# A change to a kernel

A Trainium2 kernel in Tile for eight cores. Each change is traced through the code before it is run; then its result is given, and at the end why.

## The reference

~~~python
import numpy as np
import jax
import jax.numpy as jnp
def _softmax(x, axis=-1):
    return jax.nn.softmax(x, axis=axis)
def _gelu(x):
    return jax.nn.gelu(x, approximate=True)
def _silu(x):
    return jax.nn.silu(x)
def _sigmoid(x):
    return jax.nn.sigmoid(x)
def _layernorm(x, axis=-1, eps=1e-05):
    m = jnp.mean(x, axis=axis, keepdims=True)
    v = jnp.var(x, axis=axis, keepdims=True)
    return (x - m) / jnp.sqrt(v + eps)
def _scatter_add(tgt, idx, src, axis=0):
    return tgt.at[idx].add(src)
def _segment_sum(src, seg, n):
    return jax.ops.segment_sum(src, seg, n)
kernel_name = 'mk_sandwich_d1_jaxref_r8_c86aa6'
def setup_float32(seed: int=0):
    np.random.seed(seed)
    _w = jnp.asarray
    def _L0_attn_setup():
        import jax, jax.numpy as jnp
        import numpy as np
        NUM_HEADS = 16
        EPS = 1e-05
        key = jax.random.key(0)
        k1, k2, k3 = jax.random.split(key, 3)
        b, n, d = (2, 256, 128)
        x = jax.random.normal(k1, (b, n, d), dtype=jnp.float32)
        wqkv = jax.random.normal(k2, (d, 3 * d), dtype=jnp.float32) * (1.0 / np.sqrt(d))
        wo = jax.random.normal(k3, (d, d), dtype=jnp.float32) * (1.0 / np.sqrt(d))
        return {'x': x, 'wqkv': wqkv, 'wo': wo}
    _L0_attn_in = _L0_attn_setup()
    def _L0_ffn_setup():
        import jax, jax.numpy as jnp
        import numpy as np
        L, E, H, F, K = (4, 4, 128, 512, 2)
        B, S = (4, 256)
        EPS = 1e-05
        def _moe_layer(x, rw, rb, g, b, w1, b1, w2, b2):
            logits = jnp.einsum('bsh,he->bse', x, rw) + rb
            probs = jax.nn.softmax(logits, axis=-1)
            vals, idx = jax.lax.top_k(probs, K)
            vals = vals / vals.sum(axis=-1, keepdims=True)
            mu = x.mean(axis=-1, keepdims=True)
            xc = x - mu
            xhat = xc * jax.lax.rsqrt((xc * xc).mean(axis=-1, keepdims=True) + EPS)
            xe = xhat[None] * g[:, None, None, :] + b[:, None, None, :]
            h = jax.nn.gelu(jnp.einsum('ebsh,ehf->ebsf', xe, w1) + b1[:, None, None, :], approximate=False)
            y = jnp.einsum('ebsf,efh->ebsh', h, w2) + b2[:, None, None, :]
            expert_out = x[None] + y
            comb = jnp.einsum('bsk,bske->bse', vals, jax.nn.one_hot(idx, E, dtype=x.dtype))
            return jnp.einsum('bse,ebsh->bsh', comb, expert_out)
        key = jax.random.key(0)
        ks = jax.random.split(key, 4)
        return {'hidden_states': jax.random.normal(ks[0], (B, S, H), jnp.float32), 'router_w': 0.02 * jax.random.normal(ks[1], (L, H, E), jnp.float32), 'router_b': jnp.zeros((L, E), jnp.float32), 'ln_g': jnp.ones((L, E, H), jnp.float32), 'ln_b': jnp.zeros((L, E, H), jnp.float32), 'w1': 0.02 * jax.random.normal(ks[2], (L, E, H, F), jnp.float32), 'b1': jnp.zeros((L, E, F), jnp.float32), 'w2': 0.02 * jax.random.normal(ks[3], (L, E, F, H), jnp.float32), 'b2': jnp.zeros((L, E, H), jnp.float32)}
    _L0_ffn_in = _L0_ffn_setup()
    _d = {'L0_attn_x': _L0_attn_in['x'], 'L0_attn_wqkv': _L0_attn_in['wqkv'], 'L0_attn_wo': _L0_attn_in['wo'], 'L0_ffn_router_w': _L0_ffn_in['router_w'], 'L0_ffn_router_b': _L0_ffn_in['router_b'], 'L0_ffn_ln_g': _L0_ffn_in['ln_g'], 'L0_ffn_ln_b': _L0_ffn_in['ln_b'], 'L0_ffn_w1': _L0_ffn_in['w1'], 'L0_ffn_b1': _L0_ffn_in['b1'], 'L0_ffn_w2': _L0_ffn_in['w2'], 'L0_ffn_b2': _L0_ffn_in['b2']}
    _x0 = _d['L0_attn_x']
    _d['L0_attn_x'] = jax.random.normal(jax.random.fold_in(jax.random.key(0), 1), (32, 256, 128), dtype=_x0.dtype)
    del _x0
    return _d
def reference_float32(L0_attn_x, L0_attn_wqkv, L0_attn_wo, L0_ffn_router_w, L0_ffn_router_b, L0_ffn_ln_g, L0_ffn_ln_b, L0_ffn_w1, L0_ffn_b1, L0_ffn_w2, L0_ffn_b2):
    def _L0_attn_ref(x, wqkv, wo):
        import jax, jax.numpy as jnp
        import numpy as np
        NUM_HEADS = 16
        EPS = 1e-05
        b, n, d = x.shape
        h = NUM_HEADS
        hd = d // h
        qkv = x @ wqkv
        q, k, v = jnp.split(qkv, 3, axis=-1)
        q = jax.nn.relu(q)
        k = jax.nn.relu(k)
        split_heads = lambda t: t.reshape(b, n, h, hd).transpose(0, 2, 1, 3)
        q, k, v = (split_heads(q), split_heads(k), split_heads(v))
        kv = jnp.cumsum(k[..., :, None] * v[..., None, :], axis=2)
        num = jnp.einsum('bhnd,bhnde->bhne', q, kv)
        k_sum = jnp.cumsum(k, axis=2)
        den = jnp.einsum('bhnd,bhnd->bhn', q, k_sum)[..., None] + EPS
        y = num / den
        y = y.transpose(0, 2, 1, 3).reshape(b, n, d)
        return y @ wo
    def _L0_ffn_ref(hidden_states, router_w, router_b, ln_g, ln_b, w1, b1, w2, b2):
        import jax, jax.numpy as jnp
        import numpy as np
        L, E, H, F, K = (4, 4, 128, 512, 2)
        B, S = (4, 256)
        EPS = 1e-05
        def _moe_layer(x, rw, rb, g, b, w1, b1, w2, b2):
            logits = jnp.einsum('bsh,he->bse', x, rw) + rb
            probs = jax.nn.softmax(logits, axis=-1)
            vals, idx = jax.lax.top_k(probs, K)
            vals = vals / vals.sum(axis=-1, keepdims=True)
            mu = x.mean(axis=-1, keepdims=True)
            xc = x - mu
            xhat = xc * jax.lax.rsqrt((xc * xc).mean(axis=-1, keepdims=True) + EPS)
            xe = xhat[None] * g[:, None, None, :] + b[:, None, None, :]
            h = jax.nn.gelu(jnp.einsum('ebsh,ehf->ebsf', xe, w1) + b1[:, None, None, :], approximate=False)
            y = jnp.einsum('ebsf,efh->ebsh', h, w2) + b2[:, None, None, :]
            expert_out = x[None] + y
            comb = jnp.einsum('bsk,bske->bse', vals, jax.nn.one_hot(idx, E, dtype=x.dtype))
            return jnp.einsum('bse,ebsh->bsh', comb, expert_out)
        x = hidden_states
        for l in range(L):
            x = _moe_layer(x, router_w[l], router_b[l], ln_g[l], ln_b[l], w1[l], b1[l], w2[l], b2[l])
        return x
    x = L0_attn_x
    x = x + _layernorm(_L0_attn_ref(_layernorm(x, axis=-1), L0_attn_wqkv, L0_attn_wo), axis=-1)
    x = x + _layernorm(_L0_ffn_ref(_layernorm(x, axis=-1), L0_ffn_router_w, L0_ffn_router_b, L0_ffn_ln_g, L0_ffn_ln_b, L0_ffn_w1, L0_ffn_b1, L0_ffn_w2, L0_ffn_b2), axis=-1)
    return x
_drawn_inputs = setup_float32
def setup_float32(seed=0):
    import zlib
    import numpy as np
    out = dict(_drawn_inputs(seed))
    spreads = {'L0_ffn_router_b': (0.0, 0.1),
     'L0_ffn_ln_g': (1.0, 0.6),
     'L0_ffn_ln_b': (0.0, 0.8),
     'L0_ffn_b1': (0.0, 0.535),
     'L0_ffn_b2': (0.0, 0.1)}
    factors = {}
    for name, (base, spread) in spreads.items():
        noise = np.random.default_rng([zlib.crc32(name.encode()), seed]).standard_normal(out[name].shape)
        drawn = base * np.exp(spread * noise) if base else spread * noise
        out[name] = jnp.asarray(drawn.astype(out[name].dtype))
    for name, factor in factors.items():
        out[name] = (out[name] * factor).astype(out[name].dtype)
    return out
def setup_inputs():
    return {k: jnp.asarray(v).astype(jnp.bfloat16) for k, v in setup_float32(0).items()}
def reference(**inputs):
    out = reference_float32(**{k: v.astype(jnp.float32) for k, v in inputs.items()})
    return jax.tree.map(lambda v: v.astype(jnp.bfloat16), out)
~~~

## The kernel

This version passes the check below. Parts that the changes do not touch are left out, as marked.

~~~python
import numpy as np
import ml_dtypes
import concourse.bass as bass
import concourse.tile as tile
from concourse import mybir
F32 = mybir.dt.float32
BF16 = mybir.dt.bfloat16
OP = mybir.AluOpType
AF = mybir.ActivationFunctionType
AX = mybir.AxisListType.X
EPS = 1e-5
L, E, H, F = 4, 4, 128, 512
P = 128
def input_shard_spec():
    c8 = ("core_a", "core_b", "hbm")
    return {
        "L0_attn_x": (c8, None, None),
        "L0_ffn_w1": (("core_a", "core_b"), "hbm", None, None),
        "L0_ffn_b1": (("core_a", "core_b"), "hbm", None),
        "L0_ffn_ln_g": (("core_a", "core_b"), "hbm", None),
        "L0_ffn_ln_b": (("core_a", "core_b"), "hbm", None),
    }
def _consts():
# ... lines 24 to 32 stand in the diff
            thr[:, e * 4 + f] = -1e-37 if f < e else 0.0
    thr[:, 16:20] = np.arange(4)[None, :] == (m // 8) % 4
    return ident.astype(ml_dtypes.bfloat16), cat.astype(ml_dtypes.bfloat16), thr
class Graph:
    LAT = {"PE": 200, "ACT": 175, "DVE": 150, "POOL": 130, "DMA": 0, "NET": 1350}
    SELF = {"PE": 0, "ACT": 100, "DVE": 125, "POOL": 100, "DMA": 0, "NET": 1350}
    POOLS = {"big": 2, "m": 2, "y": 2, "hT": 4, "u": 3, "uT": 3, "sT": 4, "sb2": 2}
# ... lines 40 to 43 left out
    def add(self, eng, dur, fn, r=(), w=(), alloc=None, at=0):
# ... lines 45 to 60 left out
        if eng == "PE":
            pe = dur if isinstance(dur, tuple) else (0, dur, 0)
            dur = pe[0] / 1.95 + pe[1]
        alloc = [] if alloc is None else alloc if isinstance(alloc, list) else [alloc]
        for al in alloc:
# ... lines 66 to 69 left out
        self.ops.append(dict(k=k, eng=eng, dur=dur, fn=fn, deps=deps, alloc=alloc, at=at, pe=pe,
# ... lines 71 to 73 left out
    def pe_run(self, st, pe):
        cols, fixed, cnt = pe
# ... lines 76 to 106 left out
    def order(self, key=None):
# ... lines 108 to 138 left out
        while done < n:
# ... lines 140 to 175 left out
            for t in o["toks"]:
                users[t] -= 1
                nxt = "PE" if self.allocs[t][0] in ("big", "m", "y") else "DVE"
# ... lines 179 to 189 left out
def build(g, env):
    V = env
    def one(name, shape, dt=F32):
        return ("m", name, shape, dt)
    def big(name, shape):
        return ("big", name, shape, F32)
    def yy(name, shape):
        return ("y", name, shape, F32)
    def sb(tag, name, shape, dt=BF16):
        return (tag, name, shape, dt)
    def load(tok, at):
        g.add("DMA", 0, None, w=[tok], at=at)
    for tok, at in (
        ("xnat0", 2850), ("ident", 2950), ("wqkv", 3650), ("cat", 3800), ("xnat1", 5000),
        ("gb", 5200), ("w1r", 6600), ("wo", 6200), ("b1bc", 6000), ("xres", 7000), ("rw", 8000),
        ("thr", 4200), ("rb", 8000), ("w2_0", 10000), ("w2_1", 24000), ("w2_2", 24000),
        ("w2_3", 24000), ("b2p", 20000),
# ... lines 207 to 213 stand in the diff
    def warm(k, at, n_):
        def f():
            for _ in range(n_):
                V.nc.tensor.matmul(V["warm%d" % k][:], V.ones[:], V.wrm[:], start=True, stop=True)
        g.add("PE", (512 * n_, 0, 512 * n_), f, r=["ones", "wrm"], w=["warm%d" % k],
              alloc=one("warm%d" % k, [P, 512]), at=at)
    g.add("DVE", 455, lambda: V.nc.vector.memset(V.wrm[:], 0.0), w=["wrm"], at=150)
    for k, (at, n_) in enumerate(WARM):
        warm(k, at, n_)
    def f():
        V.nc.tensor.matmul(V["pcw"][:], V.ones[:], V.wqkv[:], start=True, stop=True)
    g.add("PE", (384, 0, 384), f, r=["ones", "wqkv"], w=["pcw"], alloc=one("pcw", [P, 384]))
    def f():
        V.nc.vector.scalar_tensor_tensor(
            V.wc[:], V["pcw"][:], -1.0 / 128.0, V.wqkv[:], OP.mult, OP.add
        )
    g.add("DVE", 470, f, r=["pcw", "wqkv"], w=["wkv"])
    def f():
        V.nc.vector.tensor_reduce(V.wos[:], V.wo[:], AX, OP.add)
    g.add("DVE", 202, f, r=["wo"], w=["wos"])
    def f():
        V.nc.vector.tensor_scalar(V.wos[:], V.wos[:], -1.0 / 128.0, None, OP.mult)
    g.add("DVE", 69, f, r=["wos"], w=["wos"])
    def f():
        V.nc.vector.tensor_scalar(V.woc[:], V.wo[:], V.wos[:], None, OP.add)
    g.add("DVE", 163, f, r=["wos", "wo"], w=["woc"])
    def bn(name, src, n, rtoks, d=202):
        for t in range(n):
            def f(t=t):
                if t == 0:
                    V[name + "st"] = V.sp.tile([P, n, 6], F32, name="st", tag="st%d" % n)
                    V[name] = V.sp.tile([P, n, 2], F32, name="mv", tag="mv%d" % n)
                V.nc.vector.bn_stats(V[name + "st"][:, t, :], src(t))
            g.add("DVE", d, f, r=[rtoks[t]] + ([name + "s0"] if t else []), w=[name + "s%d" % t])
        for t in range(n):
            def f(t=t):
                V.nc.vector.bn_aggr(V[name][:, t, :], V[name + "st"][:, t, :])
            g.add("DVE", 75, f, r=[name + "s%d" % t], w=[name + ".%d" % t])
    def rstd(name, n):
        def f():
            V[name + "ve"] = V.sp.tile([P, n], F32, name="ve", tag="ve%d" % n)
            V.nc.gpsimd.tensor_scalar(V[name + "ve"][:], V[name][:, :, 1], 1.0, EPS, OP.mult, OP.add)
        g.add("POOL", 153, f, r=[name + ".%d" % t for t in range(n)], w=[name + "ve"])
        def f():
            V[name + "r"] = V.sp.tile([P, n], F32, name="rstd", tag="rs%d" % n)
            V.nc.gpsimd.tensor_tensor(V[name + "r"][:], V[name + "ve"][:], V.mhalf[:, 0:n], OP.pow)
        g.add("POOL", 983 if n == 4 else 664, f, r=[name + "ve", "mhalf"], w=[name + "r"])
    def attn_prep(a):
        h = "%d" % a
        def f():
            for t in range(4):
                V.nc.tensor.transpose(V["tp" + h][:, t, :], V.xnat[:, 4 * a + t, :], V.ident[:])
        g.add("PE", (512, 0, 512), f, r=["xnat" + h, "ident"], w=["tp" + h], alloc=one("tp" + h, [P, 4, P], BF16))
        def f():
            V.nc.scalar.activation(V.xT[a][:], V["tp" + h][:], AF.Copy)
# ... lines 269 to 271 left out
        def f():
            V.nc.gpsimd.tensor_copy(
                V.v1[a][:, :, :, 8], V["sa" + h + "r"][:].unsqueeze(2).to_broadcast([P, 4, 16])
            )
        g.add("POOL", 283, f, r=["sa" + h + "r"], w=["v18" + h])
        def f():
            V.nc.vector.reciprocal(V.r2[a][:], V["sa" + h + "ve"][:])
        g.add("DVE", 94, f, r=["sa" + h + "ve"], w=["r2" + h])
        def f():
            V.nc.vector.scalar_tensor_tensor(
                V.se[a][:], V["sa" + h + "ve"][:], EPS, V["sa" + h + "r"][:], OP.mult, OP.mult
            )
# ... lines 284 to 287 left out
        def f():
            V.nc.tensor.matmul(V["pk" + h][:, 0], V.wc[:, 128:256], xs(), start=True, stop=True)
            V.nc.tensor.matmul(V["pk" + h][:, 1], V.wc[:, 0:128], xs(), start=True, stop=True)
        g.add("PE", (1024, 0, 1024), f, r=["xT" + h, "wkv"], w=["pk" + h], alloc=big("pk" + h, [P, 2, 512]))
        if na < 4:
            def f():
                V.nc.tensor.matmul(V["pq" + h][:, 0], V.wc[:, 0:128], xs(), start=True, stop=True)
            g.add("PE", (512, 0, 512), f, r=["xT" + h, "wkv"], w=["pq" + h], alloc=one("pq" + h, [P, 1, 512]))
        def f():
            V.nc.scalar.activation(
                V.kT[a][:].rearrange("p t n -> p (t n)"), V["pk" + h][:, 0], AF.Relu
            )
        g.add("ACT", 478, f, r=["pk" + h], w=["kT" + h])
        for j in range(na):
            def f(j=j):
                V.nc.scalar.activation(
                    V.qz[a][:, j].rearrange("p t n -> p (t n)"), V["pk" + h][:, 1], AF.Relu,
# ... lines 305 to 307 left out
        if na < 4:
            def f():
                V.nc.vector.scalar_tensor_tensor(
                    V.qz[a][:, 2:4].rearrange("p j t n -> p j (t n)"),
                    V["pq" + h][:].to_broadcast([P, 2, 512]), 0.0,
                    V.thr[:, 18:20].unsqueeze(2).to_broadcast([P, 2, 512]), OP.max, OP.mult,
                )
            g.add("DVE", 1135, f, r=["pq" + h, "thr"], w=["qz2" + h, "qz3" + h])
        def f():
            V.nc.scalar.activation(V.qp[a][:].rearrange("p t n -> p (t n)"), V["pk" + h][:, 1], AF.Relu)
        g.add("ACT", 478, f, r=["pk" + h], w=["qp" + h])
        for t in range(4):
            nm = "pv%d%s" % (t, h)
            def f(t=t, nm=nm):
                V.nc.tensor.matmul(V[nm][:], V.xT[a][:, t, :], V.wc[:, 128:384], start=True, stop=True)
            g.add("PE", (256, 0, 256), f, r=["xT" + h, "wkv"], w=[nm], alloc=one(nm, [P, 256]))
            def f(t=t, nm=nm):
                V.nc.scalar.activation(V.ktok[a][:, t, :], V[nm][:, 0:128], AF.Relu)
            g.add("ACT", 158, f, r=[nm], w=["kt%d%s" % (t, h)])
            def f(t=t, nm=nm):
                V.nc.scalar.activation(
                    V.v1[a][:, t, :, 0:8], V[nm][:, 128:256].rearrange("p (h d) -> p h d", d=8),
                    AF.Copy, scale=V.r2[a][:, t : t + 1],
                )
            g.add("ACT", 251, f, r=[nm, "r2" + h, "v18" + h], w=["v%d%s" % (t, h)])
    def attn_batch(a, b):
        h = "%d" % a
        bk = "%d%s" % (b, h)
        qt = ["qz%d%s" % (j, h) for j in range(4)] + ["kT" + h]
# ... lines 337 to 343 stand in the diff
                            p0, n0 = 32 * (2 * half + k), 64 * c
                            V.nc.tensor.matmul(
# ... lines 346 to 400 stand in the diff
        bb = 2 * a + b
        def f():
            V["den" + bk] = V.sp.tile([P, 2, 16], F32, name="den")
            V.nc.vector.tensor_tensor(
                V["den" + bk][:], V["py" + bk][:, :, :, 8],
                V.se[a][:, 2 * b : 2 * b + 2].unsqueeze(2).to_broadcast([P, 2, 16]), OP.add,
            )
        g.add("DVE", 102, f, r=["py" + bk, "se" + h], w=["den" + bk])
        def f():
            V.nc.vector.reciprocal(V["den" + bk][:], V["den" + bk][:])
        g.add("DVE", 269, f, r=["den" + bk], w=["den" + bk])
        def f():
            V.nc.vector.tensor_tensor(
                V.yn[bb][:].rearrange("p t (h d) -> p (t h) d", d=8),
                V["py" + bk][:].rearrange("p t h e -> p (t h) e")[:, :, 0:8],
                V["den" + bk][:].rearrange("p t h -> p (t h)").unsqueeze(2).to_broadcast([P, 32, 8]),
                OP.mult,
            )
        g.add("DVE", 335, f, r=["py" + bk, "den" + bk], w=["yn" + bk])
        def f():
            for i in range(2):
                V.nc.tensor.transpose(V["yTp" + bk][:, i, :], V.yn[bb][:, i, :], V.ident[:])
        g.add("PE", (256, 0, 256), f, r=["yn" + bk, "ident"], w=["yTp" + bk], alloc=one("yTp" + bk, [P, 2, P], BF16))
        def f():
            V.nc.scalar.activation(V.yT[bb][:], V["yTp" + bk][:].rearrange("p t n -> p (t n)"), AF.Copy)
        g.add("ACT", 264, f, r=["yTp" + bk], w=["yT" + bk])
        def f():
            yTs = V.yT[bb][:].rearrange("p (n s) -> p s n", s=2)
            for s in range(2):
                V.nc.tensor.matmul(V["po" + bk][:, s, :], yTs[:, s, :], V.woc[:], start=True, stop=True)
        g.add("PE", (256, 109, 256), f, r=["yT" + bk, "woc"], w=["po" + bk], alloc=one("po" + bk, [P, 2, H]))
        bn("so" + bk, lambda t: V["po" + bk][:, t, :], 2, ["po" + bk] * 2, 198)
        rstd("so" + bk, 2)
        for s in range(2):
            def f(s=s):
                V.nc.vector.scalar_tensor_tensor(
                    V.x1[:, 2 * bb + s, :], V["po" + bk][:, s, :], V["so" + bk + "r"][:, s : s + 1],
                    V.xres[:, bb, s, :], OP.mult, OP.add,
                )
            g.add("DVE", 263, f, r=["po" + bk, "so" + bk + "r", "xres"], w=["x1_%d" % (2 * bb + s)])
# ... lines 441 to 475 stand in the diff
        for s in range(2):
            def f(s=s):
                V.nc.gpsimd.tensor_scalar(
# ... lines 479 to 485 stand in the diff
        g.add("PE", 110, f, r=["gb", "ident"], w=["pgb"], alloc=one("pgb", [P, 4], BF16))
        def f():
            V.nc.vector.tensor_copy(V.gT[:], V["pgb"][:, 0:2])
        g.add("DVE", 67, f, r=["pgb"], w=["gT"])
        def f():
            V.nc.vector.tensor_tensor(V.bT[:], V["pgb"][:, 2:4], V.gT[:], OP.subtract)
        g.add("DVE", 71, f, r=["pgb", "gT"], w=["bT"])
        def f():
            V.nc.vector.tensor_scalar(V.bT[:], V.bT[:], 1.0 / 128.0, None, OP.mult)
        g.add("DVE", 70, f, r=["bT"], w=["bT"])
        for k in range(2):
            def f(k=k):
                V.nc.gpsimd.tensor_scalar(
                    V.Cm[k][:], V.ident[:], V.gT[:, k : k + 1], V.bT[:, k : k + 1], OP.mult, OP.add
# ... lines 500 to 513 stand in the diff
                V.w1m[:].rearrange("p k c i -> p (k c i)"), remote_sem=V.cc.sems[4],
                repeat="R p f -> S p R f",
            )
            V.cc.wait_inc(V.cc.sems[4], inc, acquire=[V.w1a[:]])
            V.late_loads()
        g.add("POOL", 150, f, r=["w1m0", "w1m1"], w=["w1send"])
        g.add("DMA", 950, None, r=["w1send"], w=["w1net"])
        g.add("NET", 5825, None, r=["w1net"], w=["w1a"])
        for l in range(2):
            def f(l=l):
                V.nc.gpsimd.memset(V.cmbp[l][:], 0.0)
            g.add("POOL", 135, f, w=["cmbp%d" % l], at=6000)
        for l in range(4):
            def f(l=l):
                V.nc.gpsimd.memset(V.b2p[:, l], 0.0)
                if l == 3:
                    V.load_b2()
            g.add("POOL", 455, f, r=["b2z"] if l else [], w=["b2z"], at=6000)
        g.add("DMA", 2500, None, r=["b2z"], w=["b2p"])
    def router_prep():
        def f():
            V.nc.tensor.matmul(
                V["pcs"][:], V.ones[:], V.rw[:].rearrange("p l e -> p (l e)"), start=True, stop=True
            )
        g.add("PE", 40, f, r=["rw", "ones"], w=["pcs"], alloc=one("pcs", [P, 16]))
        def f():
            V.nc.vector.tensor_copy(V.cs[:], V["pcs"][:])
        g.add("DVE", 81, f, r=["pcs"], w=["cs"])
    def chain(a, l):
        c = "c%d%d" % (a, l)
        t0 = 4 * a
        ts = slice(t0, t0 + 4)
# ... lines 546 to 557 stand in the diff
            bn(c, lambda t: V.X[:, t0 + t, :], 4, ["X%d" % (t0 + t) for t in range(4)])
            rstd(c, 4)
            def f():
                V[c + "sd"] = V.sp.tile([P, 4], F32, name="std")
                V.nc.gpsimd.tensor_tensor(V[c + "sd"][:], V[c + "ve"][:], V[c + "r"][:], OP.mult)
            g.add("POOL", 150, f, r=[c + "ve", c + "r"], w=[c + "sd"])
            def f():
# ... lines 565 to 583 stand in the diff
        def f():
            for t in range(4):
                V.nc.tensor.transpose(V[c + "tp"][:, t, :], V[c + "u"][:, t, :], V.ident[:])
# ... lines 587 to 593 stand in the diff
                V.nc.tensor.matmul(
                    V[c + "lg"][:, t, :], V[c + "uT"][:, t, :], V.rw[:, l, :], start=True, stop=True
                )
        g.add("PE", 120, f, r=[c + "uT", "rw"], w=[c + "lg"], alloc=one(c + "lg", [P, 4, E]))
        def f():
            V[c + "lb"] = V.sp.tile([P, 4, E], F32, name="lb")
            V.nc.gpsimd.tensor_tensor(
                V[c + "lb"][:], mupl().unsqueeze(2).to_broadcast([P, 4, E]),
                V.cs[:, 4 * l : 4 * l + 4].unsqueeze(1).to_broadcast([P, 4, E]), OP.mult,
            )
        g.add("POOL", 169, f, r=tml + ["cs"], w=[c + "lb"])
        def f():
            V.nc.gpsimd.tensor_tensor(
                V[c + "lb"][:], V[c + "lb"][:],
                V.rb[:, 4 * l : 4 * l + 4].unsqueeze(1).to_broadcast([P, 4, E]), OP.add
            )
        g.add("POOL", 170, f, r=[c + "lb", "rb"], w=[c + "lb"])
        def dv(d, fn, r, w):
            g.add("DVE", d, fn, r=[c + x for x in r], w=[c + x for x in w])
        def f():
            V[c + "l"] = V.sp.tile([P, n, E], F32, name="lg")
            V.nc.vector.tensor_tensor(
                V[c + "l"][:], V[c + "lg"][:], std().unsqueeze(2).to_broadcast([P, n, E]), OP.mult
            )
        g.add("DVE", 85, f, r=[c + "lg"] + tsd, w=[c + "l"])
        dv(85, lambda: V.nc.vector.tensor_tensor(V[c + "l"][:], V[c + "l"][:], V[c + "lb"][:], OP.add),
           ["l", "lb"], ["l"])
        def f():
            V[c + "D"] = V.sp.tile([P, n, E, E], F32, name="D")
            V.nc.vector.tensor_tensor(
                V[c + "D"][:], V[c + "l"][:].unsqueeze(2).to_broadcast([P, n, E, E]),
                V[c + "l"][:].unsqueeze(3).to_broadcast([P, n, E, E]), OP.subtract,
# ... lines 626 to 634 left out
        def f():
            V[c + "rk"] = V.sp.tile([P, n, E], F32, name="rank")
            V.nc.vector.tensor_reduce(V[c + "rk"][:], V[c + "D"][:], AX, OP.add)
        dv(135, f, ["D"], ["rk"])
        def f():
            V[c + "mk"] = V.sp.tile([P, n, E], F32, name="msk")
            V.nc.vector.tensor_scalar(V[c + "mk"][:], V[c + "rk"][:], 1.5, 0.5, OP.is_lt, OP.mult)
        dv(77, f, ["rk"], ["mk"])
        def f():
            V[c + "ml"] = V.sp.tile([P, n, E], F32, name="ml")
            V.nc.vector.tensor_tensor(V[c + "ml"][:], V[c + "mk"][:], V[c + "l"][:], OP.mult)
        dv(85, f, ["mk", "l"], ["ml"])
        def f():
            V[c + "sm"] = V.sp.tile([P, n], F32, name="sm")
            V.nc.vector.tensor_reduce(V[c + "sm"][:], V[c + "ml"][:], AX, OP.add)
        dv(85, f, ["ml"], ["sm"])
        def f():
            V.nc.vector.tensor_tensor(
                V[c + "ml"][:], V[c + "l"][:], V[c + "sm"][:].unsqueeze(2).to_broadcast([P, n, E]),
                OP.subtract,
            )
        dv(85, f, ["l", "sm"], ["ml"])
        def f():
            V[c + "th"] = V.sp.tile([P, n, E], F32, name="th")
            V.nc.scalar.activation(V[c + "th"][:], V[c + "ml"][:], AF.Tanh)
        g.add("ACT", 107, f, r=[c + "ml"], w=[c + "th"])
        def f():
            V[c + "cb"] = V.sp.tile([P, n, E], F32, name="comb")
            V.nc.vector.scalar_tensor_tensor(
                V[c + "cb"][:], V[c + "th"][:], 1.0, V[c + "mk"][:], OP.add, OP.mult
            )
        dv(85, f, ["th", "mk"], ["cb"])
        def f():
            V.nc.gpsimd.tensor_copy(V.cmbp[a][:, 0:16], V[c + "cb"][:].rearrange("p t e -> p (t e)"))
        g.add("POOL", 136, f, r=[c + "cb"], w=["cmbp%d" % a])
        def f():
            V.nc.tensor.transpose(V[c + "pct"][:], V.cmbp[a][:], V.ident[:])
        g.add("PE", (128, 0, 128), f, r=["cmbp%d" % a, "ident"], w=[c + "pct"], alloc=one(c + "pct", [P, P], BF16))
        def f():
            V[c + "cT"] = V.sp.tile([P, P], BF16, name="combT")
            V.nc.scalar.activation(V[c + "cT"][:], V[c + "pct"][:], AF.Copy)
        g.add("ACT", 158, f, r=[c + "pct"], w=[c + "cT"])
        def f():
            for t in range(4):
                V.nc.tensor.matmul(V[c + "pb2"][:, t, :], V[c + "cT"][:], V.b2p[:, l, t, :], start=True, stop=True)
        g.add("PE", (512, 0, 512), f, r=[c + "cT", "b2p"], w=[c + "pb2"], alloc=one(c + "pb2", [P, 4, H]))
        def f():
            V.nc.scalar.activation(V[c + "sb2"][:], V[c + "pb2"][:], AF.Copy)
        g.add("ACT", 478, f, r=[c + "pb2"], w=[c + "sb2"], alloc=sb("sb2", c + "sb2", [P, 4, H], F32))
    def experts(a, l, o, n, last=False):
        c = "c%d%d" % (a, l)
        U = "%s%d" % (c, o)
        nt = n * P
        t0 = 4 * a + o
        cpt = 1024 // nt
        for e in range(E):
            hT = "%shT%d" % (U, e)
            hts = []
            for q, c0 in enumerate(range(0, 4, cpt)):
# ... lines 694 to 702 left out
                def f(c0=c0, ph=ph, hT=hT):
                    V.nc.scalar.activation(V[hT][:, c0 : c0 + cpt, :], V[ph][:], AF.Gelu)
                g.add("ACT", 904, f, r=[ph] + ([hT] if q else []), w=[hT if q == 0 else hT + "b"],
                      alloc=sb("hT", hT, [P, 4, nt]) if q == 0 else None)
                hts.append(hT if q == 0 else hT + "b")
            py = "%spy%d" % (U, e)
# ... lines 709 to 726 left out
                    def f(t=t):
                        x = V.X[:, t0 + t, :]
                        V.nc.gpsimd.tensor_tensor(x, x, V[c + "sb2"][:, o + t, :], OP.add)
                    xt = "X%d" % (t0 + t)
                    g.add("POOL", 409, f, r=[c + "sb2", xt], w=[xt])
    def final(b):
# ... lines 733 to 735 left out
        for t in range(2):
            xt = "X%d" % (2 * b + t)
            def f(t=t):
                V.nc.vector.tensor_scalar(
                    V.X[:, 2 * b + t, :], V.X[:, 2 * b + t, :], V[nm][:, t, 0:1], V[nm + "r"][:, t : t + 1],
                    OP.subtract, OP.mult,
                )
            g.add("DVE", 256, f, r=[xt, nm + "r"], w=[xt])
            def f(t=t):
                eng = V.nc.vector if b == 3 else V.nc.gpsimd
                eng.tensor_tensor(V.mine[b][:, t, :], V.X[:, 2 * b + t, :], V.x1[:, 2 * b + t, :], OP.add)
            g.add("DVE" if b == 3 else "POOL", 200 if b == 3 else 409, f,
                  r=[xt, "x1_%d" % (2 * b + t)], w=["mine%d%d" % (b, t)])
# ... lines 749 to 757 left out
        g.add("POOL", 100, f, r=["mine%d0" % b, "mine%d1" % b], w=["sent%d" % b])
# ... lines 759 to 772 left out
            if l == L - 1 and a == 1:
                experts(a, l, 0, 2)
                experts(a, l, 2, 2)
            else:
                experts(a, l, 0, 4)
# ... lines 778 to 783 stand in the diff
        return self[k]
    def __setattr__(self, k, v):
        self[k] = v
def PRIO(o, bl):
    return 100 * o["k"] - bl
def kernel(tc, ins, outs):
    nc = tc.nc
    x_in = ins["L0_attn_x"]
    out = outs[0]
    id_np, cat_np, thr_np = _consts()
    NC_ = cat_np.shape[1]
    g, V = Graph(), Env()
    build(g, V)
    order = g.order(PRIO)
    with (
        tc.sbuf_pool(name="const", bufs=1) as cp,
        tc.sbuf_pool(name="work", bufs=1) as wp,
        tc.sbuf_pool(name="small", bufs=6) as sp,
        tc.psum_pool(name="ps", bufs=1) as pp,
    ):
        V.nc, V.sp = nc, sp
        def fixed(name, shape, dt=BF16):
            t = cp.tile(shape, dt, name=name)
            V[name] = t
            return t
        xnat = fixed("xnat", [P, 8, H])
        xv = x_in.rearrange("b (t p) h -> p (b t) h", p=P)
        xres = fixed("xres", [P, 4, 2, H])
        ident = fixed("ident", [P, P])
        cat = fixed("cat", [P, NC_])
        wqkv = fixed("wqkv", [P, 3 * H])
        wo = fixed("wo", [P, H])
        thr = fixed("thr", [P, 20], F32)
# ... lines 817 to 823 stand in the diff
        nc.scalar.dma_start(ident[:], nc.inline_tensor(id_np, name="id_c")[:, :])
        nc.sync.dma_start(xnat[:, 0:4, :], xv[:, 0:4, :])
        nc.scalar.dma_start(wqkv[:], ins["L0_attn_wqkv"][:, :])
        nc.sync.dma_start(thr[:], nc.inline_tensor(thr_np, name="thr_c")[:, :])
        nc.sync.dma_start(cat[:], nc.inline_tensor(cat_np, name="cat_c")[:, :])
        nc.sync.dma_start(xnat[:, 4:8, :], xv[:, 4:8, :])
        nc.sync.dma_start(gb[0:2, :], ins["L0_ffn_ln_g"].rearrange("l e h -> (l e) h"))
# ... lines 831 to 838 stand in the diff
        )
        nc.sync.dma_start(wo[:], ins["L0_attn_wo"][:, :])
        nc.sync.dma_start(xres[:], x_in.rearrange("b (p s) h -> p b s h", s=2))
        nc.sync.dma_start(rw[:], ins["L0_ffn_router_w"].rearrange("l h e -> h l e"))
        def load_w2(l):
            nc.sync.dma_start(
                w2[l][:], ins["L0_ffn_w2"][l].rearrange("e (p c) h -> p e c h", c=4)
# ... lines 846 to 850 left out
                load_w2(l)
        def load_b2():
            for t in range(4):
                nc.sync.dma_start(
# ... lines 855 to 863 stand in the diff
        fixed("woc", [P, H])
        fixed("gT", [P, 2], F32)
        fixed("bT", [P, 2], F32)
# ... lines 867 to 873 stand in the diff
        fixed("w1m", [P, 2, 4, P])
        w1a = fixed("w1a", [P, 8, 2, 4, P])
        def fixed_n(name, k, shape, dt=BF16):
            V[name] = [cp.tile(shape, dt, name="%s%d" % (name, i)) for i in range(k)]
            return V[name]
        fixed_n("cmbp", 2, [P, P])
        fixed_n("Cm", 2, [P, P])
        fixed_n("xT", 2, [P, 4, P])
        fixed_n("kT", 2, [P, 4, P])
        fixed_n("qz", 2, [P, 4, 4, P])
# ... lines 884 to 890 stand in the diff
        fixed_n("yT", 4, [P, 256])
        fixed_n("mine", 4, [P, 2, H])
        every = fixed_n("every", 4, [P, 8, 2 * H])
        V.ov = out.rearrange("(r b) (p s) h -> b p r (s h)", r=8, s=2)
        ET = mybir.EngineType
# ... lines 896 to 898 left out
        ) as cc:
            V.cc = cc
            with tc.manual_schedule(engines={ET.PE, ET.Activation, ET.DVE, ET.Pool}):
                for k in order:
                    o = g.ops[k]
                    for tag, name, shape, dt in o["alloc"]:
                        pool = pp if tag in ("big", "m", "y") else wp
# ... lines 906 to 908 left out
~~~

## The check

Each version is built for the chip and then run in the instruction-level simulator with its race detector on. The run must end, and the outputs must be finite and agree with the reference within bounds. A version can fail by a data race, a semaphore race, a deadlock, NaN or inf, wrong values, a read of memory that it has not written, or a refusal by the build. The simulator fills memory that was never written with NaN and refuses most reads of bytes that still belong to an earlier tile. Tile gives a tile its slot at its first write; tiles of one tag take their slots in the order in which the code first writes them, while other ready work may be reordered; a deadlock over slots is found when the kernel is built.

## Change 1, to the kernel above

~~~diff
--- before.py
+++ after.py
@@ -24,9 +24,10 @@
     ident = np.eye(P, dtype=np.float32)
     m = np.arange(P)[:, None]
     mask = (np.arange(64)[None, :] >= m % 64).astype(np.float32)
+    neg = np.where(mask > 0, 0.0, -1e38).astype(np.float32)
     bd = (np.arange(16)[None, :] == (m // 8)).astype(np.float32)
     bd = np.repeat(bd, 9, axis=1)
-    cat = np.concatenate([mask, bd], axis=1)
+    cat = np.concatenate([mask, neg, bd], axis=1)
     thr = np.zeros((P, 20), np.float32)
     for e in range(4):
         for f in range(4):
@@ -207,7 +208,12 @@
     ):
         load(tok, at)
     g.add("DVE", 141, lambda: V.nc.vector.memset(V.ones[:], 1.0), w=["ones"], at=150)
+    g.add("DVE", 141, lambda: V.nc.vector.memset(V.o128[:], 1.0 / 128.0), w=["o128"], at=150)
     g.add("DVE", 16, lambda: V.nc.vector.memset(V.mhalf[:], -0.5), w=["mhalf"], at=1000)
+    def f():
+        for a in range(2):
+            V.nc.gpsimd.memset(V.kv[a][:, :, 0:5:4], 0.0)
+    g.add("POOL", 1000, f, w=["kvz"], at=300)
     def f():
         V.nc.scalar.activation(V.wos[:], V.ones[:, 0:1], AF.Gelu)
     g.add("ACT", 2700, f, r=["ones"], w=["warmact"])
@@ -337,7 +343,14 @@
         vt = ["v18" + h] + ["v%d%s" % (2 * b + i, h) for i in range(2)]
         for half in range(2):
             key = "%d%s" % (half, bk)
-            def f(half=half, key=key):
+            act = (a, b, half) in SACT
+            def f(half=half, key=key, act=act):
+                for k in range(2 * act):
+                    V.nc.tensor.matmul(
+                        V["ps" + key][:, k].rearrange("p i j n -> p (i j) n"), V.ident[:],
+                        V.nmask.unsqueeze(1).to_broadcast([P, 8, 64]),
+                        start=True, stop=False, skip_group_check=True,
+                    )
                 for i in range(2):
                     for k in range(2):
                         for c in range(2):
@@ -346,55 +359,58 @@
                                 V["ps" + key][n0 : n0 + 64, k, i],
                                 V.kT[a][p0 : p0 + 32, 2 * b + i, n0 : n0 + 64],
                                 V.qz[a][p0 : p0 + 32, :, 2 * b + i, n0 : n0 + 64],
-                                start=True, stop=True, tile_position=(p0, n0), skip_group_check=True,
+                                start=not act, stop=True, tile_position=(p0, n0), skip_group_check=True,
                             )
-            g.add("PE", (512, 90, 512), f, r=qt, w=["ps" + key], alloc=big("ps" + key, [P, 2, 2, 4, 64]))
-            def f(key=key):
+            g.add("PE", (1536, 109, 1536) if act else (512, 109, 512), f, r=qt + ["cat", "ident"], w=["ps" + key], alloc=big("ps" + key, [P, 2, 2, 4, 64]))
+            def f(key=key, act=act):
+                if act:
+                    V.nc.scalar.activation(
+                        V["sT" + key][:].rearrange("p g i j n -> p g (i j n)"),
+                        V["ps" + key][:].rearrange("p g i j n -> p g (i j n)"), AF.Relu,
+                    )
+                    return
                 V.nc.vector.tensor_tensor(
                     V["sT" + key][:].rearrange("p g i j n -> p (g i j) n"),
                     V["ps" + key][:].rearrange("p g i j n -> p (g i j) n"),
                     V.cmask.unsqueeze(1).to_broadcast([P, 16, 64]), OP.mult,
                 )
-            g.add("DVE", 1135, f, r=["ps" + key, "cat"], w=["sT" + key],
+            g.add("ACT" if act else "DVE", 904 if act else 1135, f, r=["ps" + key, "cat"], w=["sT" + key],
                   alloc=sb("sT", "sT" + key, [P, 2, 2, 4, 64]))
         def f():
-            for k, (i, n) in enumerate(((0, 64), (0, P), (1, 64))):
+            for k, i, n, s in ((1, 0, 64, 1), (2, 1, 64, 1), (2, 0, P, 0), (0, 0, P, 1)):
                 V.nc.tensor.matmul(
                     V["pkv" + bk][:, k], V.ktok[a][0:n, 2 * b + i, :],
                     V.v1[a][0:n, 2 * b + i].rearrange("p h e -> p (h e)"),
-                    start=True, stop=True, skip_group_check=True,
-                )
-        g.add("PE", (432, 60, 288), f, r=["kt%d%s" % (2 * b + i, h) for i in range(2)] + vt,
+                    start=bool(s), stop=True, skip_group_check=True,
+                )
+        g.add("PE", (576, 109, 432), f, r=["kt%d%s" % (2 * b + i, h) for i in range(2)] + vt,
               w=["pkv" + bk], alloc=one("pkv" + bk, [P, 3, 144]))
         def f():
             V.nc.vector.tensor_tensor(
-                V.kv[a][:, b], V["pkv" + bk][:], V.bdm.unsqueeze(1).to_broadcast([P, 3, 144]), OP.mult
+                V.kv[a][:, b, 1:4], V["pkv" + bk][:], V.bdm.unsqueeze(1).to_broadcast([P, 3, 144]), OP.mult
             )
         g.add("DVE", 519, f, r=["pkv" + bk, "cat"], w=["kv" + bk])
-        for i in range(2):
-            def f(i=i):
-                py = V["py" + bk][:, i]
-                flat = py.rearrange("p h e -> p (h e)")
-                q = V.qp[a][:, 2 * b + i, :]
-                kv = V.kv[a][:, b]
-                if i:
-                    V.nc.tensor.matmul(flat, q, kv[:, 1], start=True, stop=False, skip_group_check=True)
+        def f():
+            py = V["py" + bk]
+            kv = V.kv[a][:, b]
+            for i, c, mv, j in ((0, 1, kv[:, 2:5:2], 0), (1, 0, kv[:, 0:2], 0), (1, 1, kv[:, 3:4], 1)):
+                cs = slice(64 * c, 64 * c + 64)
                 V.nc.tensor.matmul(
-                    flat[64:128], q[:, 64:128], kv[:, 2 * i], start=(i == 0), stop=False,
-                    tile_position=(0, 64), skip_group_check=True,
-                )
-                for hh in range(16):
+                    py[cs, j:2].rearrange("p i h e -> p i (h e)"), V.qp[a][:, 2 * b + i, cs], mv,
+                    start=(j == 0), stop=False, tile_position=(0, 64 * c), skip_group_check=True,
+                )
+            for hh in range(16):
+                for i in range(2):
                     sT = V["sT%d%s" % (hh // 8, bk)][:, (hh // 4) % 2, i, hh % 4]
                     for c in range(2):
                         cs = slice(64 * c, 64 * c + 64)
                         V.nc.tensor.matmul(
-                            py[cs, hh, :], sT[cs], V.v1[a][cs, 2 * b + i, hh, :],
-                            start=(i == 0 and c == 0), stop=True, tile_position=(64 * c, 64 * c),
+                            py[cs, i, hh, :], sT[cs], V.v1[a][cs, 2 * b + i, hh, :],
+                            start=False, stop=True, tile_position=(64 * c, 64 * c),
                             skip_group_check=True,
                         )
-            g.add("PE", (288, 650, 432) if i else (144, 650, 288), f,
-                  r=["sT0" + bk, "sT1" + bk, "kv" + bk, "qp" + h] + vt + (["py" + bk] if i else []),
-                  w=["py" + bk], alloc=None if i else yy("py" + bk, [P, 2, 16, 9]))
+        g.add("PE", (2500, 160, 560), f, r=["sT0" + bk, "sT1" + bk, "kv" + bk, "kvz", "qp" + h] + vt,
+              w=["py" + bk], alloc=yy("py" + bk, [P, 2, 16, 9]))
     def attn_out(a, b):
         h = "%d" % a
         bk = "%d%s" % (b, h)
@@ -441,35 +457,31 @@
         sx = "sx" + bk
         bn(sx, lambda t: V.x1[:, 2 * bb + t, :], 2, ["x1_%d" % (2 * bb + s) for s in range(2)])
         sl = slice(2 * bb, 2 * bb + 2)
-        def f():
-            ve = V[sx + "ve"] = V.sp.tile([P, 2, 2], F32, name="ve2")
-            mv = V[sx]
-            V.nc.gpsimd.tensor_scalar(ve[:, 0], mv[:, :, 1], 1.0 + EPS, EPS * EPS, OP.mult, OP.add)
-            V.nc.gpsimd.tensor_scalar(ve[:, 1], mv[:, :, 1], 1.0, EPS, OP.mult, OP.add)
-        g.add("POOL", 304, f, r=[sx + ".0", sx + ".1"], w=[sx + "ve"])
-        def f():
-            V.nc.gpsimd.tensor_tensor(
-                V.f_rr[:, :, sl], V[sx + "ve"][:],
-                V.mhalf[:, 0:4].rearrange("p (a b) -> p a b", a=2), OP.pow,
-            )
-        g.add("POOL", 983, f, r=[sx + "ve", "mhalf"], w=["frr" + bk])
+        for k in range(2):
+            def f(k=k):
+                if k == 0:
+                    V[sx + "ve"] = V.sp.tile([P, 2, 2], F32, name="ve2")
+                V.nc.gpsimd.tensor_scalar(
+                    V[sx + "ve"][:, k], V[sx][:, :, 1], (1.0 + EPS, 1.0)[k], (EPS * EPS, EPS)[k], OP.mult, OP.add
+                )
+            g.add("POOL", 152, f, r=[sx + ".0", sx + ".1"] + ([sx + "ve0"] if k else []), w=[sx + "ve%d" % k])
+            def f(k=k):
+                V.nc.gpsimd.tensor_tensor(V.f_rr[:, k, sl], V[sx + "ve"][:, k], V.mhalf[:, 0:2], OP.pow)
+            g.add("POOL", 664, f, r=[sx + "ve%d" % k, "mhalf"], w=["frr%d%s" % (k, bk)])
         def f():
             sq = V["sq" + bk] = V.sp.tile([P, 2], F32, name="sq")
             V.nc.gpsimd.tensor_tensor(sq[:], V[sx + "ve"][:, 0], V.f_rr[:, 0, sl], OP.mult)
-        g.add("POOL", 146, f, r=["frr" + bk, sx + "ve"], w=["sq" + bk])
-        def f():
-            V.nc.gpsimd.tensor_tensor(V.f_mup[:, sl], V[sx][:, :, 0], V["sq" + bk][:], OP.subtract)
-        g.add("POOL", 144, f, r=["sq" + bk, sx + ".0", sx + ".1"], w=["fmup" + bk])
+        g.add("POOL", 146, f, r=["frr0" + bk, sx + "ve0"], w=["sq" + bk])
         def f():
             V.nc.gpsimd.tensor_tensor(V.f_std[:, sl], V["sq" + bk][:], V.f_rr[:, 1, sl], OP.mult)
-        g.add("POOL", 146, f, r=["sq" + bk, "frr" + bk], w=["fstd" + bk])
+        g.add("POOL", 146, f, r=["sq" + bk, "frr1" + bk], w=["fstd" + bk])
         def f():
             V.nc.gpsimd.tensor_scalar(V.f_nstd[:, sl], V.f_std[:, sl], -1.0, 0.0, OP.mult, OP.add)
         g.add("POOL", 152, f, r=["fstd" + bk], w=["fnstd" + bk])
         def f():
             V["nmr" + bk] = V.sp.tile([P, 2], F32, name="nmr")
             V.nc.gpsimd.tensor_tensor(V["nmr" + bk][:], V[sx][:, :, 0], V.f_rr[:, 1, sl], OP.mult)
-        g.add("POOL", 146, f, r=["frr" + bk, sx + ".0", sx + ".1"], w=["nmr" + bk])
+        g.add("POOL", 146, f, r=["frr1" + bk, sx + ".0", sx + ".1"], w=["nmr" + bk])
         def f():
             V.nc.gpsimd.tensor_scalar(V["nmr" + bk][:], V["nmr" + bk][:], -1.0, 0.0, OP.mult, OP.add)
         g.add("POOL", 152, f, r=["nmr" + bk], w=["nmr" + bk])
@@ -479,7 +491,7 @@
                     V.X[:, 2 * bb + s, :], V.x1[:, 2 * bb + s, :], V.f_rr[:, 1, 2 * bb + s : 2 * bb + s + 1],
                     V["nmr" + bk][:, s : s + 1], OP.mult, OP.add,
                 )
-            g.add("POOL", 421, f, r=["x1_%d" % (2 * bb + s), "frr" + bk, "nmr" + bk], w=["X%d" % (2 * bb + s)])
+            g.add("POOL", 421, f, r=["x1_%d" % (2 * bb + s), "frr1" + bk, "nmr" + bk], w=["X%d" % (2 * bb + s)])
     def fold():
         def f():
             V.nc.tensor.transpose(V["pgb"][:], V.gb[:], V.ident[0:4, 0:4])
@@ -500,14 +512,15 @@
                 )
             g.add("POOL", 421, f, r=["gT", "bT", "ident"], w=["Cm%d" % k])
             def f(k=k):
-                V.nc.tensor.matmul(V["pf%d" % k][:], V.Cm[k][:], V.w1r[:, k, :], start=True, stop=True)
-            g.add("PE", (512, 0, 512), f, r=["Cm%d" % k, "w1r"], w=["pf%d" % k], alloc=one("pf%d" % k, [P, F]))
+                V.nc.tensor.matmul(V["pf%d" % k][:], V.Cm[k][:], V.w1r[:, k, :], start=True, stop=False)
+                V.nc.tensor.matmul(V["pf%d" % k][:], V.o128[:], V.b1r[:, k, :], start=False, stop=True)
+            g.add("PE", (1024, 0, 516), f, r=["Cm%d" % k, "w1r", "b1bc", "o128"], w=["pf%d" % k],
+                  alloc=one("pf%d" % k, [P, F]))
             def f(k=k):
-                V.nc.vector.scalar_tensor_tensor(
-                    V.w1m[:, k], V.b1bc[:, k].rearrange("p (i c) -> p c i", c=4), 1.0 / 128.0,
-                    V["pf%d" % k][:].rearrange("p (i c) -> p c i", c=4), OP.mult, OP.add,
-                )
-            g.add("DVE", 602, f, r=["pf%d" % k, "b1bc"], w=["w1m%d" % k])
+                V.nc.scalar.activation(
+                    V.w1m[:, k], V["pf%d" % k][:].rearrange("p (i c) -> p c i", c=4), AF.Copy
+                )
+            g.add("ACT", 478, f, r=["pf%d" % k], w=["w1m%d" % k])
         def f():
             inc = V.cc.remote_dma_broadcast_einops(
                 V.w1a[:].rearrange("p r k c i -> p r (k c i)"),
@@ -546,12 +559,11 @@
         bks = ["0%d" % a, "1%d" % a]
         n = 4
         if l == 0:
-            mup = lambda: V.f_mup[:, ts]
+            mean = lambda t: V["sx%d%d" % (t // 2, a)][:, t % 2, 0:1]
             r_ = lambda: V.f_rr[:, 0, ts]
             std = lambda: V.f_std[:, ts]
             mupl = lambda: V.f_nstd[:, ts]
-            tm = ["fmup" + k for k in bks]
-            tr_ = ["frr" + k for k in bks]
+            tr_ = ["frr0" + k for k in bks]
             tsd = ["fstd" + k for k in bks]
             tml = ["fnstd" + k for k in bks]
         else:
@@ -565,19 +577,20 @@
                 V[c + "mup"] = V.sp.tile([P, 4], F32, name="mup")
                 V.nc.gpsimd.tensor_tensor(V[c + "mup"][:], V[c][:, :, 0], V[c + "sd"][:], OP.subtract)
             g.add("POOL", 148, f, r=[c + "sd"] + [c + ".%d" % t for t in range(4)], w=[c + "mup"])
-            mup = mupl = lambda: V[c + "mup"][:]
+            mean = lambda t: V[c][:, t, 0:1]
+            mupl = lambda: V[c + "mup"][:]
             r_ = lambda: V[c + "r"][:]
             std = lambda: V[c + "sd"][:]
-            tm, tml, tr_, tsd = [c + "mup"], [c + "mup"], [c + "r"], [c + "sd"]
+            tml, tr_, tsd = [c + "mup"], [c + "r"], [c + "sd"]
         for t in range(4):
             def f(t=t):
                 src = V.x1 if l == 0 else V.X
                 V.nc.vector.tensor_scalar(
-                    V[c + "u"][:, t, :], src[:, t0 + t, :], mup()[:, t : t + 1], r_()[:, t : t + 1],
+                    V[c + "u"][:, t, :], src[:, t0 + t, :], mean(t), r_()[:, t : t + 1],
                     OP.subtract, OP.mult,
                 )
             k = t // 2
-            tt = tm + tr_ if l else [tm[k], tr_[k]]
+            tt = [c + ".%d" % t] + tr_ if l else ["sx%s.%d" % (bks[k], t % 2), tr_[k]]
             g.add("DVE", 256, f, r=tt + [("x1_%d" if l == 0 else "X%d") % (t0 + t)] + ([c + "u"] if t else []),
                   w=[c + "u" if t == 0 else c + "u%d" % t],
                   alloc=sb("u", c + "u", [P, 4, H]) if t == 0 else None)
@@ -587,7 +600,7 @@
         g.add("PE", (512, 0, 512), f, r=[c + "u"] + [c + "u%d" % t for t in range(1, 4)] + ["ident"], w=[c + "tp"],
               alloc=one(c + "tp", [P, 4, P], BF16))
         def f():
-            V.nc.vector.tensor_copy(V[c + "uT"][:], V[c + "tp"][:])
+            V.nc.vector.tensor_scalar(V[c + "uT"][:], V[c + "tp"][:], 1.0, None, OP.add)
         g.add("DVE", 331, f, r=[c + "tp"], w=[c + "uT"], alloc=sb("uT", c + "uT", [P, 4, P]))
         def f():
             for t in range(4):
@@ -778,6 +791,7 @@
     for b in range(4):
         final(b)
 WARM = ((800, 1), (800, 1), (800, 1), (800, 1), (800, 1), (3900, 2))
+SACT = ((0, 0, 1), (0, 1, 1))
 QD = (2, 0)
 class Env(dict):
     def __getattr__(self, k):
@@ -817,7 +831,7 @@
         rw = fixed("rw", [P, L, E])
         rb = fixed("rb", [P, L * E])
         gb = fixed("gb", [4, H])
-        b1bc = fixed("b1bc", [P, 2, F])
+        b1r = fixed("b1r", [1, 2, F])
         b2p = fixed("b2p", [P, L, 4, H])
         w1r = fixed("w1r", [P, 2, F])
         w2 = V.w2 = [cp.tile([P, E, 4, H], BF16, name=f"w2_{l}") for l in range(L)]
@@ -831,8 +845,8 @@
         nc.sync.dma_start(gb[2:4, :], ins["L0_ffn_ln_b"].rearrange("l e h -> (l e) h"))
         nc.sync.dma_start(w1r[:], ins["L0_ffn_w1"].rearrange("l e h f -> h (l e) f"))
         nc.sync.dma_start(
-            b1bc[:].rearrange("p a f -> p (a f)"),
-            ins["L0_ffn_b1"].rearrange("l e f -> (l e f)").partition_broadcast(P),
+            b1r[:].rearrange("p a f -> p (a f)"),
+            ins["L0_ffn_b1"].rearrange("l e f -> (l e f)").partition_broadcast(1),
         )
         nc.sync.dma_start(
             rb[:], ins["L0_ffn_router_b"].rearrange("l e -> (l e)").partition_broadcast(P)
@@ -855,9 +869,10 @@
                     b2p[4 * t : 4 * t + 4, :, t, :], ins["L0_ffn_b2"].rearrange("l e h -> e l h")
                 )
         V.late_loads, V.load_b2 = late_loads, load_b2
-        V.cmask, V.bdm = cat[:, 0:64], cat[:, 64:208]
+        V.cmask, V.nmask, V.bdm = cat[:, 0:64], cat[:, 64:128], cat[:, 128:272]
         fixed("ones", [P, P])
         fixed("wrm", [P, 512])
+        fixed("o128", [1, P])
         fixed("mhalf", [P, 8], F32)
         fixed("wc", [P, 384])
         fixed("wos", [P, 1], F32)
@@ -867,7 +882,6 @@
         fixed("cs", [P, 16], F32)
         fixed("x1", [P, 8, H], F32)
         fixed("X", [P, 8, H], F32)
-        fixed("f_mup", [P, 8], F32)
         fixed("f_rr", [P, 2, 8], F32)
         fixed("f_std", [P, 8], F32)
         fixed("f_nstd", [P, 8], F32)
@@ -884,7 +898,7 @@
         fixed_n("v1", 2, [P, 4, 16, 9])
         fixed_n("qp", 2, [P, 4, P])
         fixed_n("ktok", 2, [P, 4, P])
-        fixed_n("kv", 2, [P, 2, 3, 144])
+        fixed_n("kv", 2, [P, 2, 5, 144])
         fixed_n("r2", 2, [P, 4], F32)
         fixed_n("se", 2, [P, 4], F32)
         fixed_n("yn", 4, [P, 2, H])
~~~

### Trace

**Step 1. The diff in its order.**
- `_consts`: adds `neg` (0 or -1e38), so `cat` is 64+64+144 = 272 columns.
- Memsets: `o128` on DVE; slots 0 and 4 of `kv` on POOL, token `kvz`.
- Scores: for `SACT` keys, an identity matmul writes `nmask` into each bank of `ps`, scores use `start=False`, and an ACT Relu replaces the DVE multiply.
- `pkv`: four matmuls in a new order; the results go to `kv[:, b, 1:4]`.
- `py`: one op for both `i`, with three history matmuls, then 64 small ones.
- `ve`/`pow` on POOL are split by `k`; `f_mup` is gone.
- Fold: `b1` enters `pf` through a K=1 matmul; ACT copies to `w1m`.
- Chain: `u` subtracts the mean; `uT` adds 1.0.
- Allocations: `b1r`, `o128`, `kv` with 5 slots, `cat` views.

**Step 2. Does the mask by addition give the same scores?** The stationary operand is `V.ident`, so column n of `nmask` lands on its own partition; the other products are zero times a finite number. -1e38 lies inside bf16 range, so no inf forms. The output `ps[:, k]` viewed as [P, 8, 64] is 512 fp32, exactly bank k. `start=True` clears and then sets the bits for all columns and quadrants; the scores then use `start=not act`, which is False, and add. Where n >= m%64 the addend is 0. Elsewhere the sum stays near -1e38 and Relu makes it 0. The unmasked scores are products of Relu outputs with selector entries 0 or 1, so Relu leaves them alone. Values are equal for act True and False.

**Step 3. Do row tiles collide in `ps`?** For half=1, k=0 gives p0=64 and k=1 gives p0=96, each in its own bank. Within bank k every score matmul has one p0; c selects partitions 0-63 or 64-127. The identity matmul uses all 128 rows and precedes them in PE order. The Trainium skill's PSUM page describes the collision as two different row tiles of one tiling mode in one bank and quadrant; here each bank sees one row tile of the 32-row mode. It also says PSUM writes land in issue order. The two ACT-read banks are handed over by Tile's dependencies.

**Step 4. `pkv` written-bits.** Trips: k=1 (i=0, 64 rows, start), k=2 (i=1, 64 rows, start), k=2 (i=0, 128 rows, no start), k=0 (i=0, 128 rows, start). The bank holds 432 fp32, 1728 bytes. Trip 2 clears the bits of k=1 but keeps its data, which is finished. Trip 3 finds the bits of columns 288-431 set by trip 2 with nothing between, so it adds. Trip 4 clears bits only. After it: pkv0 = block 0, pkv1 = first half of block 0, pkv2 = block 0 plus first half of block 1. Had trip 4 come between 2 and 3, the sum would be lost; it does not.

**Step 5. `py` history.** `kv` slots are 0 = zero, 1 = block 0, 2 = half of block 0, 3 = prefix to block 1's middle, 4 = zero.
- First trip (0, 1, `kv[:, 2:5:2]`, 0): slots 2 and 4, out partitions 64-127, i 0 and 1, start. i=0 gets q·half; i=1 gets 0.
- Middle (1, 0, `kv[:, 0:2]`, 0): slots 0 and 1, partitions 0-63, start. i=0 gets 0; i=1 gets q·block 0.
- Last (1, 1, `kv[:, 3:4]`, 1): partitions 64-127, i=1, `start=(j == 0)` False, so it adds q·prefix to 0.

Query i=0 is used against slot 4 and i=1 against slot 0, both zero, so no foreign term enters. Does the second start clear the first's bits? It covers quadrants 0-1; the first covered 2-3. All 288 columns of all four quadrants now have bits set, so the 64 small matmuls with `start=False` all add: hh=0, i=0, c=0 at rows 0-63, and finally hh=15, i=1, c=1 at 64-127. The c=0 and c=1 row tiles write different quadrants. Shapes agree: [64, 2, 144] and [64, 1, 144].

**Step 6. Who writes slots 0 and 4?** `V.nc.gpsimd.memset(V.kv[a][:, :, 0:5:4], 0.0)` for a = 0, 1, both b. `py` lists `kvz`, so the memset is issued earlier and Tile sees write before read. The DVE write to `1:4` is disjoint. SBUF is legal for GpSimd.

**Step 7. `ve` and `pow`.** The tile is created at k=0; k=1 lists `ve0`. k=0 gives var(1+EPS)+EPS², k=1 var+EPS, as before. `sq` reads ve[:,0] and rr[:,0] with tokens `frr0` and `ve0`; `fstd` uses `frr1`; `nmr` and `X` use rr[:,1] with `frr1`. `[P, 2]` operands all match `mhalf[:, 0:2]`.

**Step 8. Fold.** `o128` [1,128] and `b1r[:, k, :]` [1,512] start at partition 0. The sum adds b1/128 to each of 128 rows, the old term; 1/128 is exact in bf16. `start=False` follows the full matmul of the same bank. The local b1 shard is 1·2·512 = 1024 elements, filling `b1r` under token `b1bc`. ACT reads PSUM and writes `w1m` [P,4,128], which `w1send` awaits.

**Step 9. Is `u` still right?** Before, u was (x-(mean-std))·r = xhat+1. Now u = (x-mean)·r, and `V[c + "tp"][:], 1.0, None, OP.add` restores +1 after the transpose. Thus `lg` still holds xhat·rw + cs, which `mupl` corrects: -std·cs at l=0, (mean-sd)·cs later. Tile t of half a uses `sx{t//2}{a}`; bb = 2a + t//2, so the name matches, and token `sx0a.0` is what `bn` writes. Both pointer scalars are fp32 [P,1]. No printed line still reads `f_mup`, `fmup` or `mup()`.

**Step 10. Does the longer life of the `mv2` tile deadlock?** `small` has 6 buffers, and `Graph.POOLS` does not model them. If first writes go so00, sx00, so10, sx10, so01, sx01, so11, sx11, the eighth needs a freed slot, and sx00's is now freed only after `u` of chain (0,0), tiles 0 and 1. Those DVE ops need `x1_0`, `x1_1`, `frr000` and a `u` slot, and none of these depends on batch (1,1). A deadlock needs the scheduler to place the last attention output's `bn_aggr` before those `u` ops, though they become ready once batch (0,0) and its POOL chain are done. The scheduler body and the call sequence are left out, so this is likely safe but not closed. For l >= 1, `mv4` has six tiles over three layers and two halves: no reuse.

**Step 11. Space.** Growth is 128 B in `cat`, 2304 B in `kv`, 256 B in `o128`: small.

**Step 12. Weighing.** The arithmetic holds everywhere. The riskiest access is the accumulation without start in `py`; the two starting matmuls, covering partitions 64-127 and 0-63 over both i, close it. The residual doubt is slot order in `mv2`, a possible deadlock only on an unusual DVE order. The forecast is a pass.

Verdict before the run: it passes the check (chance of passing: 82 in 100).

### Result

The version passed the check.

## Why change 1 passed

A near version gave wrong values:

~~~text
AssertionError: relative error 5.230030e-01 > 2e-2
assert 0.5230029921766839 < 0.02
~~~

From that version to this one (the hunks that bear on the fault; 2 others are left out):

~~~diff
--- before.py
+++ after.py
@@ -374,5 +378,5 @@
                   alloc=sb("sT", "sT" + key, [P, 2, 2, 4, 64]))
         def f():
-            for k, i, n, s in ((0, 0, 64, 1), (2, 1, 64, 1), (1, 0, P, 1), (2, 0, P, 0)):
+            for k, i, n, s in ((1, 0, 64, 1), (2, 1, 64, 1), (2, 0, P, 0), (0, 0, P, 1)):
                 V.nc.tensor.matmul(
                     V["pkv" + bk][:, k], V.ktok[a][0:n, 2 * b + i, :],
@@ -384,14 +388,15 @@
         def f():
             V.nc.vector.tensor_tensor(
-                V.kv[a][:, b], V["pkv" + bk][:], V.bdm.unsqueeze(1).to_broadcast([P, 3, 144]), OP.mult
+                V.kv[a][:, b, 1:4], V["pkv" + bk][:], V.bdm.unsqueeze(1).to_broadcast([P, 3, 144]), OP.mult
             )
         g.add("DVE", 519, f, r=["pkv" + bk, "cat"], w=["kv" + bk])
         def f():
             py = V["py" + bk]
-            for k, (i, c) in enumerate(((0, 1), (1, 0), (1, 1))):
+            kv = V.kv[a][:, b]
+            for i, c, mv, j in ((0, 1, kv[:, 2:5:2], 0), (1, 0, kv[:, 0:2], 0), (1, 1, kv[:, 3:4], 1)):
                 cs = slice(64 * c, 64 * c + 64)
                 V.nc.tensor.matmul(
-                    py[cs, i].rearrange("p h e -> p (h e)"), V.qp[a][:, 2 * b + i, cs], V.kv[a][:, b, k],
-                    start=True, stop=False, tile_position=(0, 64 * c), skip_group_check=True,
+                    py[cs, j:2].rearrange("p i h e -> p i (h e)"), V.qp[a][:, 2 * b + i, cs], mv,
+                    start=(j == 0), stop=False, tile_position=(0, 64 * c), skip_group_check=True,
                 )
             for hh in range(16):
@@ -402,8 +407,8 @@
                         V.nc.tensor.matmul(
                             py[cs, i, hh, :], sT[cs], V.v1[a][cs, 2 * b + i, hh, :],
-                            start=(i == 0 and c == 0), stop=True, tile_position=(64 * c, 64 * c),
+                            start=False, stop=True, tile_position=(64 * c, 64 * c),
                             skip_group_check=True,
                         )
-        g.add("PE", (2356, 160, 2356 / 5), f, r=["sT0" + bk, "sT1" + bk, "kv" + bk, "qp" + h] + vt,
+        g.add("PE", (2500, 160, 560), f, r=["sT0" + bk, "sT1" + bk, "kv" + bk, "kvz", "qp" + h] + vt,
               w=["py" + bk], alloc=yy("py" + bk, [P, 2, 16, 9]))
     def attn_out(a, b):
~~~

The easiest place to break is accumulation in a shared PSUM bank. The deciding rule is on the skill's PSUM page: a matmul that starts a group clears the written-bits of the whole bank on the quadrants it writes, and a later matmul without start overwrites where the bit is clear.

In the near version, `pkv` ran `(2, 1, 64, 1), (1, 0, P, 1), (2, 0, P, 0)`. The start into k=1 cleared the bits of k=2, so the last matmul overwrote the half-block sum from i=1.

Its `py` history also used `start=True` three times. The one for (1, 1) cleared the i=0 bits on partitions 64-127. Then `start=(i == 0 and c == 0)` cleared the i=1 bits on partitions 0-63, so the next small matmuls there overwrote the history. Lost history is finite, which fits `relative error 5.230030e-01 > 2e-2`. The message names neither place; by the printed lines both lose history.

Here `(2, 1, 64, 1), (2, 0, P, 0), (0, 0, P, 1)` puts no start between the two k=2 matmuls. `start=(j == 0)` starts once per partition half over both i, and every small matmul has `start=False`.

The older passing kernel had `start=(i == 0 and c == 0)` too. There all of i=0 ran before i=1 wrote. The i=0 history started partitions 64-127 only, and the i=1 history started all 128 partitions after i=0 was finished.

The trace in hindsight. The forecast was right. Steps 4 and 5 decided it: written-bits followed trip by trip through `pkv` and `py`.

Step 2: "column n of `nmask` lands on its own partition" is false; row m of `nmask` does, and its columns run along the free dimension.

Step 9: "(x-(mean-std))·r" is false at l=0, where `f_mup` subtracted `sq`, and `f_std` is `sq` times `f_rr[:, 1]`; the +1 still follows.

Step 10: "`mv4` has six tiles" and "no reuse" are false. `sa0` and `sa1` likely use that tag too, since `V["sa" + h + "r"]` broadcasts to `[P, 4, 16]`: eight tiles, six slots.

Its `mv2` deadlock doubt rested on left-out calls; the pass settles it for this build. Row-tile timing on a chip: not run.

To carry over. When several accumulation groups are packed into one PSUM bank or their matmuls reordered, replay the written-bits in issue order and check that no start on the same quadrants falls between a group's first matmul and its last.
